# A change to a kernel

A Trainium2 kernel in raw Bass. Each change is traced through the code before it is run; then its result is given, and at the end why.

## The inputs

From the reference program:

~~~python
kernel_name = 'mk_seq_postln_d1_jaxref_r8_b0e0e8'
~~~

The reference program's inputs, by name, type and shape:

~~~text
L0_attn_x: float32 [16, 256, 256]
L0_attn_Wu: float32 [256, 256]
L0_attn_bu: float32 [256]
L0_attn_Wv: float32 [256, 256]
L0_attn_bv: float32 [256]
L0_attn_Wg1: float32 [64, 256]
L0_attn_bg1: float32 [64]
L0_attn_Wg2: float32 [256, 64]
L0_attn_bg2: float32 [256]
L0_attn_conv_w: float32 [256, 1, 3]
L0_attn_conv_b: float32 [256]
L0_ffn_w_gate_up: float32 [2048, 256]
L0_ffn_w_proj: float32 [256, 1024]
~~~

## The kernel

This version passes the check below. Parts that the changes do not touch are left out, as marked.

~~~python
from contextlib import ExitStack
import concourse.bass as bass
from concourse import mybir
ALU = mybir.AluOpType
ACT = mybir.ActivationFunctionType
AX_X = mybir.AxisListType.X
F32 = mybir.dt.float32
F32R = mybir.dt.float32r
BF16 = mybir.dt.bfloat16
F16 = mybir.dt.float16
ADD_ALL_MAX = bass.bass_isa.ReduceOp.max
P = 128
LN_EPS = 1e-5
RMS_EPS = 2.0 ** -23
GROUP = 64
ROUND = 1.5 * 2.0 ** 23
def linear_attention_ternary_ffn(nc, x, Wu, bu, Wv, bv, Wg1, bg1, Wg2, bg2, conv_w, conv_b,
                                 w_gate_up, w_proj, out):
    batches, L, D = x.shape
    R = Wu.shape[0]
    DH = Wg1.shape[0]
    H = w_proj.shape[1]
    UB = 2
    UT = UB * L
    UNITS = batches // UB
    KD, KR, KH = D // P, R // P, H // P
    TT = UT // P
    QP = 4
    QB = KH // QP
    PP = 2
    QCOL = 2 * QB * D
    QG = QCOL // GROUP
# ... lines 33 to 36 left out
    with ExitStack() as ctx:
        def sb(name, shape, dt=F32):
            return ctx.enter_context(nc.sbuf_tensor(name, shape, dt))
        def sem(name):
            return ctx.enter_context(nc.semaphore(name))
        ident = sb("ident", [P, P])
# ... lines 43 to 46 left out
        wu_nat = sb("wu_nat", [P, KR, D])
        wv_nat = sb("wv_nat", [P, KR, D])
        wg1_nat = sb("wg1_nat", [P, D])
        wg2_nat = sb("wg2_nat", [P, KR, 2, DH])
        bu_sb, bv_sb, bg2_sb = (sb(n, [P, KR]) for n in ("bu_sb", "bv_sb", "bg2_sb"))
        bg2_half = sb("bg2_half", [P, KR])
        bg1_sb = sb("bg1_sb", [P, 1])
        cw_sb = sb("cw_sb", [P, KD, 3])
        cw_mid = sb("cw_mid", [P, KD])
        cb_sb = sb("cb_sb", [P, KD])
        wuT_hi, wuT_lo = sb("wuT_hi", [P, KD, R], F32R), sb("wuT_lo", [P, KD, R], F32R)
        wvT_hi, wvT_lo = sb("wvT_hi", [P, KD, R], F32R), sb("wvT_lo", [P, KD, R], F32R)
        wg1T_hi, wg1T_lo = sb("wg1T_hi", [P, KD, P], F32R), sb("wg1T_lo", [P, KD, P], F32R)
        wg2T_hi, wg2T_lo = sb("wg2T_hi", [P, KR, P], F32R), sb("wg2T_lo", [P, KR, P], F32R)
        wgu_nat = sb("wgu_nat", [P, QP, 2 * QB, D])
        wp_nat = sb("wp_nat", [P, PP, H])
        w_bf = sb("w_bf", [P, QP + PP, QCOL], BF16)
        w_t = sb("w_t", [P, QP + PP, QCOL], BF16)
        w_sum = sb("w_sum", [P, QG])
        w_scale = sb("w_scale", [P, QP + PP, QG], BF16)
        w_rscale = sb("w_rscale", [P, QG])
        wguT = sb("wguT", [P, KD, 2 * H], BF16)
        wpT = sb("wpT", [P, KH, D], BF16)
        top = sb("top", [P, 4])
# ... lines 71 to 92 left out
        SQ = 4
# ... lines 94 to 101 left out
        ps_attn = ctx.enter_context(nc.psum_tensor("ps_attn", [P, 2, UT], F32))
        ps_gu = ctx.enter_context(nc.psum_tensor("ps_gu", [P, 2, 2, UT], F32))
        ps_down = ctx.enter_context(nc.psum_tensor("ps_down", [P, TT, D], F32))
        gu_pairs = [ps_gu[:, 0], ps_gu[:, 1], ps_down[:].rearrange("p (s a) d -> p s (a d)", s=2)]
        ps_ytok = ps_gu[:, 0].rearrange("p a b -> p (a b)").rearrange("p (t d) -> p t d", d=D)
        ps_x1T = ps_attn
        ps_ss = ps_gu[:, 1, 0, 0:2 * TT].rearrange("p (t e) -> p t e", e=2)
        ident_zero, ident_ready = sem("ident_zero"), sem("ident_ready")
        consts_dve, restart_ready, bias_ready = sem("consts_dve"), sem("restart_ready"), sem("bias_ready")
        x_in = [sem("x_in_even"), sem("x_in_odd")]
        w_small_in, wu_in, wv_in, wg_in, proj_in = (sem(n) for n in ("w_small_in", "wu_in", "wv_in", "wg_in", "proj_in"))
        gu_in = [sem(f"gu_in{q}") for q in range(QP)]
        wa_turned, wa_hi, wa_lo = sem("wa_turned"), sem("wa_hi"), sem("wa_lo")
        w_cast, w_chain, w_ternary, w_quant = (sem(n) for n in ("w_cast", "w_chain", "w_ternary", "w_quant"))
        pool_chain = sem("pool_chain")
        w_turned, w_evac = sem("w_turned"), sem("w_evac")
        scale_top, scale_all, alpha_ready = sem("scale_top"), sem("scale_all"), sem("alpha_ready")
        x_turned, x_copied, x_hi, x_lo = sem("x_turned"), sem("x_copied"), sem("x_hi"), sem("x_lo")
        conv_mid, conv_tap = sem("conv_mid"), sem("conv_tap")
        h1_mm, h1_relu, h1_hi, h1_lo = sem("h1_mm"), sem("h1_relu"), sem("h1_hi"), sem("h1_lo")
# ... lines 122 to 129 left out
        gu_mm, silu_made, h_made, h_hi, h_lo = (sem(n) for n in ("gu_mm", "silu_made", "h_made", "h_hi", "h_lo"))
        sq_made, sq_added, sqs_hi, sqs_lo = sem("sq_made"), sem("sq_added"), sem("sqs_hi"), sem("sqs_lo")
        ss_mm, down_mm, rms_based, rms_ready = sem("ss_mm"), sem("down_mm"), sem("rms_based"), sem("rms_ready")
        z_made, bn2_stats, bn2_mom, bn2_veps = sem("z_made"), sem("bn2_stats"), sem("bn2_mom"), sem("bn2_veps")
        bn2_rstd, bn2_shift, out_norm = sem("bn2_rstd"), sem("bn2_shift"), sem("out_norm")
        out_free = sem("out_free")
        def before(k):
            return k - 3 if k >= 3 else max(m for m in range(KH) if m % 3 == k % 3) - KH
        def later(u):
            return not isinstance(u, int) or u > 0
        block = ctx.enter_context(nc.Block())
        @block.sync
        def _(sp):
# ... lines 143 to 151 left out
            load_x(0, 0)
            sp.dma_start(wg1_nat[0:DH, :], Wg1).then_inc(wg_in, 16)
            sp.dma_start(wg1_nat[DH:P, :], Wg1).then_inc(wg_in, 16)
            for e in range(2):
                sp.dma_start(wg2_nat[:, :, e], Wg2.rearrange("(c p) h -> p c h", p=P)).then_inc(wg_in, 16)
# ... lines 157 to 170 left out
            sp.wait_ge(out_free, 16 * (UNITS + 1))
        @block.gpsimd
        def _(pool):
            nc.gpsimd.memset(ident[:], 0.0).then_inc(ident_zero, 1)
            nc.gpsimd.memset(ident_bf[:], 0.0).then_inc(ident_zero, 1)
            pool.wait_ge(ident_zero, 2)
            for m in (ident, ident_bf):
                nc.gpsimd.affine_select(out=m[:], in_=m[:], compare_op=ALU.not_equal, fill=1.0, base=0,
                                        pattern=[[-1, P]], channel_multiplier=1).then_inc(ident_ready, 1)
            def finish_weights(q, whole):
                pool.wait_ge(w_ternary, q + 1)
                if whole:
                    t = w_t[:, q].rearrange("p (g e) -> p g e", e=GROUP)
                    nc.gpsimd.tensor_tensor(t, t, w_scale[:, q].unsqueeze(2).to_broadcast([P, QG, GROUP]),
                                            ALU.mult).then_inc(pool_chain, 1)
                    pool.wait_ge(pool_chain, q + 1 + q - QP)
                nc.gpsimd.tensor_tensor(w_t[:, q], w_t[:, q], w_bf[:, q], ALU.subtract).then_inc(pool_chain, 1)
                pool.wait_ge(pool_chain, q + 1 + (q - QP + 1 if whole else 0))
                nc.gpsimd.tensor_tensor(w_bf[:, q], w_t[:, q], w_bf[:, q], ALU.add).then_inc(w_quant, 1)
            def ln1_root(j, c):
                pool.wait_ge(bn1_veps, 2 * j + c + 1)
                nc.gpsimd.tensor_tensor(rstd1[:], veps1[:], minus_half[:], ALU.pow).then_inc(bn1_rstd, 1)
            def ln2_root(j, c):
                pool.wait_ge(bn2_veps, 2 * j + c + 1)
                nc.gpsimd.tensor_tensor(rstd2[:], veps2[:], minus_half[:], ALU.pow).then_inc(bn2_rstd, 1)
            def rms_root(j, c):
                pool.wait_ge(rms_based, 2 * j + c + 1)
                nc.gpsimd.tensor_tensor(rms_inv[:], rms_base[:], minus_half[:], ALU.pow).then_inc(rms_ready, 1)
            def add_square(j, c, k):
# ... lines 200 to 205 left out
                first = sq[:, 0] if k == 1 else sq_sum[:]
                nc.gpsimd.tensor_tensor(sq_sum[:], first, sq[:, k % SQ], ALU.add).then_inc(sq_added, 1)
            def split_go(j, c):
                u = 2 * j + c
                pool.wait_ge(go_hi, KR * (u + 1))
                if later(u):
                    pool.wait_ge(uv_mm, u)
                nc.gpsimd.tensor_tensor(goT_lo[:, 1], goT[:, 1], goT_hi[:, 1].bitcast(F32),
                                        ALU.subtract).then_inc(go_lo_pool, 1)
            def first_part(j, c):
                if later(2 * j + c):
                    rms_root(j, c - 1)
                    ln2_root(j, c - 1)
                add_square(j, c, 1)
            def second_part(j, c, attn=True):
                add_square(j, c, 2)
                add_square(j, c, 3)
                if attn:
                    split_go(j, c + 1)
                for k in range(4, KH):
                    add_square(j, c, k)
                if attn:
                    ln1_root(j, c + 1)
            pool.wait_ge(consts_dve, 3)
            finish_weights(0, False)
            split_go(0, 0)
            finish_weights(1, False)
            ln1_root(0, 0)
            finish_weights(2, False)
            finish_weights(3, False)
            pool.wait_ge(scale_top, 1)
            nc.gpsimd.partition_all_reduce(top[:, 1:2], top[:, 0:1], P, ADD_ALL_MAX).then_inc(scale_all, 1)
            finish_weights(4, True)
            finish_weights(5, True)
            first_part(0, 0)
            with pool.Fori(0, UNITS // 2 - 1) as j:
# ... lines 242 to 250 left out
        def _(act):
            act.dma_start(wu_nat[:], Wu.rearrange("(c p) d -> p c d", p=P)).then_inc(wu_in, 16)
            act.dma_start(wv_nat[:], Wv.rearrange("(c p) d -> p c d", p=P)).then_inc(wv_in, 16)
            small = [(bu_sb[:], bu.rearrange("(c p) -> p c", p=P)), (bv_sb[:], bv.rearrange("(c p) -> p c", p=P)),
                     (bg2_sb[:], bg2.rearrange("(c p) -> p c", p=P)), (cb_sb[:], conv_b.rearrange("(c p) -> p c", p=P)),
                     (cw_sb[:], conv_w.rearrange("(c p) o k -> p c (o k)", p=P)),
                     (bg1_sb[0:DH, :], bg1.rearrange("(p o) -> p o", o=1)),
                     (bg1_sb[DH:P, :], bg1.rearrange("(p o) -> p o", o=1))]
            with nc.allow_non_contiguous_dma(reason="a few small vectors, one value per partition"):
                for dst, src in small:
                    act.dma_start(dst, src).then_inc(w_small_in, 16)
            def attn_weights():
                act.wait_ge(wa_turned, 1)
                for n, dst in enumerate((wuT_hi, wvT_hi)):
                    nc.scalar.activation(dst[:], ps_gu[:, 0, n].rearrange("p (k r) -> p k r", k=KD), ACT.Copy).then_inc(wa_hi, 1)
                act.wait_ge(wa_turned, 2)
                for n, dst in enumerate((wg1T_hi, wg2T_hi)):
                    nc.scalar.activation(dst[:], ps_gu[:, 1, 0, n * 2 * P:(n + 1) * 2 * P].rearrange("p (k r) -> p k r", k=KD),
                                         ACT.Copy).then_inc(wa_hi, 1)
            def cast_weights(q):
                src = wgu_nat[:, q].rearrange("p b d -> p (b d)") if q < QP else wp_nat[:, q - QP]
                if q < QP:
                    act.wait_ge(gu_in[q], 32)
                else:
                    act.wait_ge(proj_in, 16)
                nc.scalar.activation(w_bf[:, q], src, ACT.Copy).then_inc(w_cast, 1)
            def evacuate_gate_up(q):
                act.wait_ge(w_turned, q + 1)
                bank = ps_gu[:, q // 2, q % 2].bitcast(BF16)
                for k in range(KD):
                    src = bank.rearrange("p (k s m) -> p k s m", k=KD, s=2)[:, k]
                    dst = wguT[:, k].rearrange("p (s q m) -> p s q m", s=2, q=QP)[:, :, q]
                    nc.scalar.activation(dst, src, ACT.Copy).then_inc(w_evac, 1)
            def evacuate_proj(q):
                act.wait_ge(w_turned, QP + q + 1)
                src = ps_down[:, 2 * q:2 * q + 2].rearrange("p a b -> p (a b)").bitcast(BF16)
                nc.scalar.activation(wpT[:, :, q * P:(q + 1) * P], src.rearrange("p (k m) -> p k m", k=KH),
                                     ACT.Copy).then_inc(w_evac, 1)
            def copy_x(j, c):
                u = 2 * j + c
                act.wait_ge(x_turned, u + 1)
                if later(u):
                    act.wait_ge(x_lo, u)
                    act.wait_ge(conv_tap, 2 * KD * u)
                nc.scalar.activation(xT[:], ps_attn[:], ACT.Copy).then_inc(x_copied, 1)
            def round_x(j, c):
                u = 2 * j + c
                act.wait_ge(x_copied, u + 1)
                if later(u):
                    act.wait_ge(v_mm, u)
                nc.scalar.activation(xT_hi[:], xT[:], ACT.Copy).then_inc(x_hi, 1)
            def conv_middle(j, c):
                u = 2 * j + c
                if later(u):
                    act.wait_ge(y_made, u)
                else:
                    act.wait_ge(bias_ready, 2)
                for k in range(KD):
                    nc.scalar.activation(convT[:, k], xT[:, k], ACT.Identity, bias=cb_sb[:, k:k + 1],
                                         scale=cw_mid[:, k:k + 1]).then_inc(conv_mid, 1)
            def relu_h1(j, c):
                u = 2 * j + c
                act.wait_ge(h1_mm, u + 1)
                if later(u):
                    act.wait_ge(h1_lo, u)
                nc.scalar.activation(h1[:], ps_attn[:, 0], ACT.Relu, bias=bg1_sb[:, 0:1]).then_inc(h1_relu, 1)
                act.wait_ge(h1_relu, u + 1)
                if later(u):
                    act.wait_ge(gate_mm, u)
                nc.scalar.activation(h1_parts[:], h1[:], ACT.Copy).then_inc(h1_hi, 1)
            def tanh_gates(j, c):
                u = 2 * j + c
                act.wait_ge(gate_mm, u + 1)
                if later(u):
                    act.wait_ge(vg_made, KR * u)
                for m in range(KR):
                    nc.scalar.activation(gateT[:, m], ps_attn[:, m], ACT.Tanh, bias=bg2_half[:, m:m + 1],
                                         scale=0.5).then_inc(gate_tanh, 1)
# ... lines 329 to 341 left out
            def round_x1(j, c):
                u = 2 * j + c
                act.wait_ge(x1_turned, u + 1)
                if later(u):
                    act.wait_ge(gu_mm, KH * u)
                nc.scalar.activation(x1T_hi[:], ps_x1T[:], ACT.Copy).then_inc(x1_hi, 1)
            def silu_gate(j, c, k):
                u = 2 * j + c
                act.wait_ge(gu_mm, KH * u + k + 1)
                if k >= 3 or later(u):
                    act.wait_ge(h_made, KH * u + before(k) + 1)
                nc.scalar.activation(silu[:, k % 3], gu_pairs[k % 3][:, 0], ACT.Silu).then_inc(silu_made, 1)
            def round_h(j, c, k):
                u = 2 * j + c
                act.wait_ge(h_made, KH * u + k + 1)
                if k == 0 and later(u):
                    act.wait_ge(down_mm, TT * u)
                nc.scalar.activation(hT_hi[:, k], hT[:, k % 3], ACT.Copy).then_inc(h_hi, 1)
                if k >= SQ:
                    act.wait_ge(sq_added, (KH - 1) * u + max(1, k - SQ))
                elif k == 0 and later(u):
                    act.wait_ge(sq_added, (KH - 1) * u)
                nc.scalar.activation(sq[:, k % SQ], hT[:, k % 3], ACT.Square, scale=2.0 ** -9).then_inc(sq_made, 1)
# ... lines 365 to 375 left out
            def first_part(j, c, attn=True):
                if attn:
                    relu_h1(j, c + 1)
                silu_gate(j, c, 0)
                silu_gate(j, c, 1)
                round_h(j, c, 0)
                if attn:
                    tanh_gates(j, c + 1)
                silu_gate(j, c, 2)
                round_h(j, c, 1)
                if later(2 * j + c):
                    normalize2(j, c - 1)
            def second_part(j, c, attn=True, ahead=True):
                round_h(j, c, 2)
                silu_gate(j, c, 3)
                silu_gate(j, c, 4)
                round_h(j, c, 3)
                if attn:
                    round_go(j, c + 1)
                silu_gate(j, c, 5)
                round_h(j, c, 4)
                silu_gate(j, c, 6)
                round_h(j, c, 5)
                round_h(j, c, 6)
                silu_gate(j, c, 7)
                round_h(j, c, 7)
                if ahead:
                    copy_x(j, c + 2)
                if attn:
                    normalize1(j, c + 1)
                round_square_sum(j, c)
                if ahead:
                    round_x(j, c + 2)
                if attn:
                    round_x1(j, c + 1)
                if ahead:
                    conv_middle(j, c + 2)
            attn_weights()
            copy_x(0, 0)
            round_x(0, 0)
            conv_middle(0, 0)
            cast_weights(0)
            cast_weights(1)
            relu_h1(0, 0)
            tanh_gates(0, 0)
            cast_weights(2)
            cast_weights(3)
            round_go(0, 0)
            cast_weights(QP)
            cast_weights(QP + 1)
            copy_x(0, 1)
            normalize1(0, 0)
            round_x(0, 1)
            round_x1(0, 0)
            conv_middle(0, 1)
            for q in range(QP):
                evacuate_gate_up(q)
            for q in range(PP):
                evacuate_proj(q)
            first_part(0, 0)
            with act.Fori(0, UNITS // 2 - 1) as j:
                for c in range(2):
                    second_part(j, c)
# ... lines 439 to 444 left out
        def _(dve):
            nc.vector.memset(minus_half[:], -0.5).then_inc(consts_dve, 1)
            nc.vector.memset(ones_h[:], 1.0).then_inc(consts_dve, 1)
            nc.vector.memset(restart[:], 1.0).then_inc(consts_dve, 1)
            dve.wait_ge(consts_dve, 3)
            nc.vector.memset(restart[:].rearrange("p (s l) -> p s l", l=L)[:, :, 0:1], 0.0).then_inc(out_free, 16)
            dve.wait_ge(w_small_in, 16 * 7)
            nc.vector.tensor_scalar(cw_mid[:], cw_sb[:, :, 1], 1.0, None, ALU.add).then_inc(bias_ready, 1)
            nc.vector.tensor_scalar(bg2_half[:], bg2_sb[:], 0.5, None, ALU.mult).then_inc(bias_ready, 1)
            def attn_weights():
                parts = [(wuT_hi, wuT_lo, ps_gu[:, 0, 0]), (wvT_hi, wvT_lo, ps_gu[:, 0, 1]),
                         (wg1T_hi, wg1T_lo, ps_gu[:, 1, 0, 0:2 * P]), (wg2T_hi, wg2T_lo, ps_gu[:, 1, 0, 2 * P:4 * P])]
                for n, (hi, lo, ps) in enumerate(parts):
                    dve.wait_ge(wa_hi, n + 1 if n < 2 else 4)
                    nc.vector.tensor_tensor(lo[:], ps.rearrange("p (k r) -> p k r", k=KD), hi[:].bitcast(F32),
                                            ALU.subtract).then_inc(wa_lo, 1)
            chained = [0]
            def link(instruction):
                chained[0] += 1
                instruction.then_inc(w_chain, 1)
                dve.wait_ge(w_chain, chained[0])
            def quantize(q):
                dve.wait_ge(w_cast, q + 1)
                w = w_bf[:, q].rearrange("p (g e) -> p g e", e=GROUP)
                t = w_t[:, q].rearrange("p (g e) -> p g e", e=GROUP)
                link(nc.vector.tensor_reduce(w_sum[:], w, AX_X, ALU.add, apply_absolute_value=True))
                link(nc.vector.tensor_scalar(w_scale[:, q], w_sum[:], 1.0 / GROUP, 1e-8, ALU.mult, ALU.max))
                link(nc.vector.reciprocal(w_rscale[:], w_scale[:, q]))
                link(nc.vector.tensor_tensor(t, w, w_rscale[:].unsqueeze(2).to_broadcast([P, QG, GROUP]), ALU.mult))
                link(nc.vector.tensor_scalar(w_t[:, q], w_t[:, q], -1.0, 1.0, ALU.max, ALU.min))
                rounded = nc.vector.tensor_scalar(w_t[:, q], w_t[:, q], ROUND, ROUND, ALU.add, ALU.subtract)
                if q >= QP:
                    rounded.then_inc(w_ternary, 1)
                else:
                    link(rounded)
                    nc.vector.tensor_tensor(t, t, w_scale[:, q].unsqueeze(2).to_broadcast([P, QG, GROUP]),
                                            ALU.mult).then_inc(w_ternary, 1)
            def hidden_scale():
                nc.vector.tensor_reduce(top[:, 0:1], w_scale[:, 0:QP].rearrange("p q g -> p (q g)"), AX_X,
                                        ALU.max).then_inc(scale_top, 1)
                dve.wait_ge(scale_all, 1)
                link(nc.vector.tensor_tensor(top[:, 2:3], top[:, 1:2], top[:, 1:2], ALU.mult))
                link(nc.vector.reciprocal(top[:, 3:4], top[:, 2:3]))
                link(nc.vector.tensor_scalar(alpha[:], top[:, 3:4], 2.0 ** 15 / (2 * D) ** 2, None, ALU.mult))
                link(nc.vector.tensor_tensor(top[:, 2:3], alpha[:], alpha[:], ALU.mult))
                nc.vector.tensor_scalar(alpha_eps[:], top[:, 2:3], RMS_EPS, None, ALU.mult).then_inc(alpha_ready, 1)
                dve.wait_ge(alpha_ready, 1)
            def split_x(j, c):
                u = 2 * j + c
                dve.wait_ge(x_hi, u + 1)
                if later(u):
                    dve.wait_ge(v_mm, u)
                nc.vector.tensor_tensor(xT_lo[:], xT[:], xT_hi[:].bitcast(F32), ALU.subtract).then_inc(x_lo, 1)
            def conv_taps(j, c, tap):
                u = 2 * j + c
                to, of = (slice(1, L), slice(0, L - 1)) if tap == 0 else (slice(0, L - 1), slice(1, L))
                if tap == 0:
                    dve.wait_ge(conv_mid, KD * (u + 1))
                else:
                    dve.wait_ge(conv_tap, KD * (2 * u + 1))
                for k in range(KD):
                    acc = convT[:, k].rearrange("p (b l) -> p b l", b=UB)[:, :, to]
                    src = xT[:, k].rearrange("p (b l) -> p b l", b=UB)[:, :, of]
                    nc.vector.scalar_tensor_tensor(acc, src, cw_sb[:, k, tap:tap + 1], acc, ALU.mult,
                                                   ALU.add).then_inc(conv_tap, 1)
            def split_h1(j, c):
                u = 2 * j + c
                dve.wait_ge(h1_hi, u + 1)
                nc.vector.tensor_tensor(h1_parts[DH:P, :], h1[DH:P, :], h1_parts[DH:P, :].bitcast(F32),
                                        ALU.subtract).then_inc(h1_lo, 1)
            def gates(j, c):
                u = 2 * j + c
                dve.wait_ge(gate_tanh, KR * (u + 1))
                nc.vector.tensor_scalar(gateT[:], gateT[:], 1.0, None, ALU.add).then_inc(gate_ready, 1)
            def gate_u(j, c):
                u = 2 * j + c
                dve.wait_ge(gate_ready, u + 1)
                dve.wait_ge(u_mm, u + 1)
                for m in range(KR):
                    nc.vector.scalar_tensor_tensor(ugT[:, m], ps_attn[:, m], bu_sb[:, m:m + 1], gateT[:, m],
                                                   ALU.add, ALU.mult).then_inc(ug_made, 1)
                dve.wait_ge(ug_made, KR * (u + 1))
                nc.vector.tensor_tensor_scan(cumT[:].rearrange("p m t -> p (m t)"), restart[:],
                                             ugT[:].rearrange("p m t -> p (m t)"), 0.0, ALU.mult,
                                             ALU.add).then_inc(cum_made, 1)
# ... lines 530 to 541 left out
            def split_go(j, c):
                u = 2 * j + c
                dve.wait_ge(go_hi, KR * u + 1)
                if later(u):
                    dve.wait_ge(uv_mm, u)
                nc.vector.tensor_tensor(goT_lo[:, 0], goT[:, 0], goT_hi[:, 0].bitcast(F32),
                                        ALU.subtract).then_inc(go_lo_dve, 1)
# ... lines 549 to 574 left out
            def shift_y(j, c):
                dve.wait_ge(bn1_rstd, 2 * j + c + 1)
                nc.vector.scalar_tensor_tensor(shift1[:], mom1[:, 0], -0.5, rstd1[:], ALU.mult,
                                               ALU.mult).then_inc(bn1_shift, 1)
            def split_x1(j, c):
                u = 2 * j + c
                dve.wait_ge(x1_hi, u + 1)
                if later(u):
                    dve.wait_ge(gu_mm, KH * u)
                nc.vector.tensor_tensor(x1T_lo[:], ps_x1T[:], x1T_hi[:], ALU.subtract).then_inc(x1_lo, 1)
            def make_h(j, c, k):
                u = 2 * j + c
                dve.wait_ge(silu_made, KH * u + k + 1)
                if k >= 3 or later(u):
                    dve.wait_ge(sq_made, KH * u + before(k) + 1)
                    dve.wait_ge(h_lo, KH * u + before(k) + 1)
                nc.vector.scalar_tensor_tensor(hT[:, k % 3], gu_pairs[k % 3][:, 1], alpha[:, 0:1], silu[:, k % 3],
                                               ALU.mult, ALU.mult).then_inc(h_made, 1)
            def split_h(j, c, k):
                u = 2 * j + c
                dve.wait_ge(h_hi, KH * u + k + 1)
                if k == 0 and later(u):
                    dve.wait_ge(down_mm, TT * u)
                nc.vector.tensor_tensor(hT_lo[:, k], hT[:, k % 3], hT_hi[:, k], ALU.subtract).then_inc(h_lo, 1)
# ... lines 599 to 624 left out
            def first_part(j, c, attn=True):
                previous = later(2 * j + c)
                if previous:
                    rms_under_root(j, c - 1)
                    add_ffn(j, c - 1)
                if attn:
                    split_h1(j, c + 1)
                make_h(j, c, 0)
                if previous:
                    stats_z(j, c - 1)
                make_h(j, c, 1)
                split_h(j, c, 0)
                if attn:
                    gates(j, c + 1)
                if previous:
                    shift_z(j, c - 1)
                make_h(j, c, 2)
                split_h(j, c, 1)
                if attn:
                    gate_u(j, c + 1)
            def second_part(j, c, attn=True, ahead=True):
                split_h(j, c, 2)
                make_h(j, c, 3)
                if attn:
                    conv_taps(j, c + 1, 0)
                    gate_v(j, c + 1)
                make_h(j, c, 4)
                split_h(j, c, 3)
                if attn:
                    split_go(j, c + 1)
                make_h(j, c, 5)
                split_h(j, c, 4)
                make_h(j, c, 6)
                split_h(j, c, 5)
                if attn:
                    conv_taps(j, c + 1, 2)
                split_h(j, c, 6)
                if attn:
                    add_conv(j, c + 1)
                make_h(j, c, 7)
                split_h(j, c, 7)
                if attn:
                    stats_y(j, c + 1)
                    shift_y(j, c + 1)
                split_square_sum(j, c)
                if ahead:
                    split_x(j, c + 2)
                if attn:
                    split_x1(j, c + 1)
            attn_weights()
            split_x(0, 0)
            conv_taps(0, 0, 0)
            conv_taps(0, 0, 2)
            quantize(0)
            split_h1(0, 0)
            gates(0, 0)
            gate_u(0, 0)
            quantize(1)
            gate_v(0, 0)
            split_go(0, 0)
            quantize(2)
            add_conv(0, 0)
            stats_y(0, 0)
            quantize(3)
            shift_y(0, 0)
            hidden_scale()
            split_x(0, 1)
            split_x1(0, 0)
            quantize(QP)
            quantize(QP + 1)
            first_part(0, 0)
            with dve.Fori(0, UNITS // 2 - 1) as j:
                for c in range(2):
                    second_part(j, c)
# ... lines 699 to 705 left out
            shift_z(0, UNITS - 1)
        @block.tensor
        def _(pe):
            def attn_weights():
                pe.wait_ge(ident_ready, 2)
                for n, (loaded, nat) in enumerate(((wu_in, wu_nat), (wv_in, wv_nat))):
                    pe.wait_ge(loaded, 16)
                    for k in range(KD):
                        for m in range(KR):
                            last = nc.tensor.transpose(ps_gu[:, 0, n, k * R + m * P:k * R + (m + 1) * P],
                                                       nat[:, m, k * P:(k + 1) * P], ident[:])
                last.then_inc(wa_turned, 1)
                pe.wait_ge(wg_in, 64)
                for k in range(KD):
                    nc.tensor.transpose(ps_gu[:, 1, 0, k * P:(k + 1) * P], wg1_nat[:, k * P:(k + 1) * P], ident[:])
                for m in range(KR):
                    last = nc.tensor.transpose(ps_gu[:, 1, 0, (2 + m) * P:(3 + m) * P],
                                               wg2_nat[:, m].rearrange("p e h -> p (e h)"), ident[:])
                last.then_inc(wa_turned, 1)
            def turn_gate_up(q):
                pe.wait_ge(w_quant, q + 1)
                if q == 0:
                    pe.wait_ge(wa_lo, 4)
                bank = ps_gu[:, q // 2, q % 2].bitcast(BF16)
                for k in range(KD):
                    for b in range(2 * QB):
                        at = (k * 2 * QB + b) * P
                        last = nc.tensor.transpose(bank[:, at:at + P],
                                                   w_bf[:, q, b * D + k * P:b * D + (k + 1) * P], ident_bf[:])
                last.then_inc(w_turned, 1)
            def turn_proj(q):
                pe.wait_ge(w_quant, QP + q + 1)
                bank = ps_down[:, 2 * q:2 * q + 2].rearrange("p a b -> p (a b)").bitcast(BF16)
                for k in range(KH):
                    last = nc.tensor.transpose(bank[:, k * P:(k + 1) * P], w_bf[:, QP + q, k * P:(k + 1) * P], ident_bf[:])
                last.then_inc(w_turned, 1)
            def turn_x(j, c):
                u = 2 * j + c
                pe.wait_ge(x_in[c % 2], 16 * (j + c // 2 + 1))
                if later(u):
                    pe.wait_ge(y_made, u)
                for k in range(KD):
                    for t in range(TT):
                        last = nc.tensor.transpose(ps_attn[:, k, t * P:(t + 1) * P],
                                                   x_tok[:, c % 2, t, k * P:(k + 1) * P], ident[:])
                last.then_inc(x_turned, 1)
            def three_products(dst, w_hi, w_lo, a_hi, a_lo, kk, m):
                n = 0
                for k in range(kk):
# ... lines 755 to 758 left out
                return last
            def h1_products(j, c):
                u = 2 * j + c
                pe.wait_ge(x_lo, u + 1)
                if later(u):
                    pe.wait_ge(x1_lo, u)
                three_products(ps_attn[:, 0], wg1T_hi, wg1T_lo, xT_hi, xT_lo, KD, 0).then_inc(h1_mm, 1)
            def gate_products(j, c):
                u = 2 * j + c
                pe.wait_ge(h1_lo, u + 1)
                for m in range(KR):
                    nc.tensor.matmul(ps_attn[:, m], wg2T_hi[:, m], h1_parts[:], start=True, stop=False)
                    last = nc.tensor.matmul(ps_attn[:, m], wg2T_lo[:, m], h1_parts[:], start=False, stop=True)
                last.then_inc(gate_mm, 1)
            def u_products(j, c):
                u = 2 * j + c
                pe.wait_ge(gate_tanh, KR * (u + 1))
                for m in range(KR):
                    last = three_products(ps_attn[:, m], wuT_hi, wuT_lo, xT_hi, xT_lo, KD, m)
                last.then_inc(u_mm, 1)
# ... lines 779 to 801 left out
            def turn_x1(j, c, ahead=True):
                u = 2 * j + c
                if ahead:
                    pe.wait_ge(x_copied, u + 2)
                pe.wait_ge(x1_norm, TT * (u + 1))
                for k in range(KD):
                    for t in range(TT):
                        last = nc.tensor.transpose(ps_x1T[:, k, t * P:(t + 1) * P],
                                                   x1_tok[:, c % 2, t, k * P:(k + 1) * P], ident[:])
                last.then_inc(x1_turned, 1)
            def gate_up(j, c, k):
                u = 2 * j + c
                if k == 0:
                    pe.wait_ge(x1_lo, u + 1)
                elif k >= 3:
                    pe.wait_ge(h_made, KH * u + before(k) + 1)
                elif later(u) and k == 1:
                    pe.wait_ge(rms_based, u)
                elif later(u):
                    pe.wait_ge(z_made, TT * u)
                for s in range(2):
                    n = 0
                    for kd in range(KD):
                        for a in (x1T_hi, x1T_lo):
                            last = nc.tensor.matmul(gu_pairs[k % 3][:, s], wguT[:, kd, s * H + k * P:s * H + (k + 1) * P],
                                                    a[:, kd], start=(n == 0), stop=(n == 2 * KD - 1))
                            n += 1
                last.then_inc(gu_mm, 1)
# ... lines 830 to 848 left out
            def first_part(j, c, attn=True):
                if attn:
                    h1_products(j, c + 1)
                gate_up(j, c, 0)
                gate_up(j, c, 1)
                if attn:
                    gate_products(j, c + 1)
                gate_up(j, c, 2)
                if attn:
                    u_products(j, c + 1)
            def second_part(j, c, attn=True, ahead=True):
                gate_up(j, c, 3)
                if attn:
                    v_products(j, c + 1)
                for k in range(4, KH - 1):
                    gate_up(j, c, k)
                if attn:
                    uv_products(j, c + 1)
                gate_up(j, c, KH - 1)
                if attn:
                    turn_y(j, c + 1)
                if ahead:
                    turn_x(j, c + 2)
                down(j, c, 0)
                down(j, c, 1)
                down(j, c, 2)
                if attn:
                    turn_x1(j, c + 1, ahead)
                down(j, c, 3)
                square_sums(j, c)
            attn_weights()
            turn_x(0, 0)
            pe.wait_ge(wa_lo, 4)
            pe.wait_ge(x_copied, 1)
            h1_products(0, 0)
            gate_products(0, 0)
            u_products(0, 0)
            v_products(0, 0)
            uv_products(0, 0)
            turn_y(0, 0)
            turn_x(0, 1)
            turn_x1(0, 0)
            for q in range(QP):
                turn_gate_up(q)
            for q in range(PP):
                turn_proj(q)
            pe.wait_ge(w_evac, KD * QP + PP)
            pe.wait_ge(consts_dve, 3)
            first_part(0, 0)
            with pe.Fori(0, UNITS // 2 - 1) as j:
                for c in range(2):
                    second_part(j, c)
# ... lines 901 to 904 left out
_INS = ['L0_attn_x', 'L0_attn_Wu', 'L0_attn_bu', 'L0_attn_Wv', 'L0_attn_bv', 'L0_attn_Wg1', 'L0_attn_bg1',
        'L0_attn_Wg2', 'L0_attn_bg2', 'L0_attn_conv_w', 'L0_attn_conv_b', 'L0_ffn_w_gate_up', 'L0_ffn_w_proj']
def kernel(**inputs):
# ... lines 908 to 913 left out
    for name in _INS:
        a = _np.ascontiguousarray(inputs[name])
        arrays[f"in_{name}"] = a
        args.append(nc.dram_tensor(f"in_{name}", a.shape, _mybir.dt.from_np(a.dtype), kind="ExternalInput").ap())
    shape = inputs["L0_attn_x"].shape
    out = nc.dram_tensor("out_0_dram", shape, _mybir.dt.float32, kind="ExternalOutput").ap()
# ... lines 920 to 923 left out
~~~

## The check

Each version is built for the chip and then run in the instruction-level simulator with its race detector on. The run must end, and the outputs must be finite and agree with the reference within bounds. A version can fail by a data race, a semaphore race, a deadlock, NaN or inf, wrong values, a read of memory that it has not written, or a refusal by the build. The simulator fills memory that was never written with NaN and refuses most reads of bytes that still belong to an earlier tile. The race detector takes semaphore waits and drains, with what follows from them, as order. Queue order serves between TensorE's matmuls and transposes, except in the row-tile case below; on another engine it does not order a compute instruction's write after an earlier compute instruction's read, whatever the distance. It also counts as data races, when nothing orders them, two engines on one PSUM bank and 32-partition quadrant, reads included; two matmuls from different row tiles of one tiling mode into one bank and quadrant; and two Pool instructions in which different Q7 cores both read or both write the same 16 partitions, the cores being counted from each operand's start partition. A wait on an engine's compute instruction covers its earlier compute instructions. Most reads of SBUF or PSUM bytes last written under another tensor's name are refused, padding included.

## Change 1, to the kernel above

~~~diff
--- before.py
+++ after.py
@@ -64,7 +64,7 @@
         w_t = sb("w_t", [P, QP + PP, QCOL], BF16)
         w_sum = sb("w_sum", [P, QG])
         w_scale = sb("w_scale", [P, QP + PP, QG], BF16)
-        w_rscale = sb("w_rscale", [P, QG])
+        w_rscale = sb("w_rscale", [P, QP + PP, QG])
         wguT = sb("wguT", [P, KD, 2 * H], BF16)
         wpT = sb("wpT", [P, KH, D], BF16)
         top = sb("top", [P, 4])
@@ -105,6 +105,7 @@
         gu_pairs = [ps_gu[:, 0], ps_gu[:, 1], ps_down[:].rearrange("p (s a) d -> p s (a d)", s=2)]
         ps_ytok = ps_gu[:, 0].rearrange("p a b -> p (a b)").rearrange("p (t d) -> p t d", d=D)
         ps_x1T = ps_attn
+        w_banks = [ps_gu[:, 1, 0], ps_gu[:, 1, 1], gu_pairs[2][:, 0], gu_pairs[2][:, 1], ps_gu[:, 0, 0], ps_gu[:, 0, 1]]
         ps_ss = ps_gu[:, 1, 0, 0:2 * TT].rearrange("p (t e) -> p t e", e=2)
         ident_zero, ident_ready = sem("ident_zero"), sem("ident_ready")
         consts_dve, restart_ready, bias_ready = sem("consts_dve"), sem("restart_ready"), sem("bias_ready")
@@ -133,6 +134,11 @@
         z_made, bn2_stats, bn2_mom, bn2_veps = sem("z_made"), sem("bn2_stats"), sem("bn2_mom"), sem("bn2_veps")
         bn2_rstd, bn2_shift, out_norm = sem("bn2_rstd"), sem("bn2_shift"), sem("out_norm")
         out_free = sem("out_free")
+        def turned(bank, at):
+            return bank[:, at:at + 2 * P].rearrange("p (k r) -> p k r", k=KD)
+        wa_parts = [[((wg1T_hi, wg1T_lo), turned(ps_gu[:, 1, 0], 0)), ((wg2T_hi, wg2T_lo), turned(ps_gu[:, 1, 0], 2 * P))],
+                    [((wuT_hi, wuT_lo), ps_gu[:, 0, 0].rearrange("p (k r) -> p k r", k=KD))],
+                    [((wvT_hi, wvT_lo), ps_gu[:, 0, 1].rearrange("p (k r) -> p k r", k=KD))]]
         def before(k):
             return k - 3 if k >= 3 else max(m for m in range(KH) if m % 3 == k % 3) - KH
         def later(u):
@@ -171,6 +177,14 @@
             sp.wait_ge(out_free, 16 * (UNITS + 1))
         @block.gpsimd
         def _(pool):
+            small = [(bu_sb[:], bu.rearrange("(c p) -> p c", p=P)), (bv_sb[:], bv.rearrange("(c p) -> p c", p=P)),
+                     (bg2_sb[:], bg2.rearrange("(c p) -> p c", p=P)), (cb_sb[:], conv_b.rearrange("(c p) -> p c", p=P)),
+                     (cw_sb[:], conv_w.rearrange("(c p) o k -> p c (o k)", p=P)),
+                     (bg1_sb[0:DH, :], bg1.rearrange("(p o) -> p o", o=1)),
+                     (bg1_sb[DH:P, :], bg1.rearrange("(p o) -> p o", o=1))]
+            with nc.allow_non_contiguous_dma(reason="a few small vectors, one value per partition"):
+                for dst, src in small:
+                    pool.dma_start(dst, src).then_inc(w_small_in, 16)
             nc.gpsimd.memset(ident[:], 0.0).then_inc(ident_zero, 1)
             nc.gpsimd.memset(ident_bf[:], 0.0).then_inc(ident_zero, 1)
             pool.wait_ge(ident_zero, 2)
@@ -228,13 +242,13 @@
                     ln1_root(j, c + 1)
             pool.wait_ge(consts_dve, 3)
             finish_weights(0, False)
+            finish_weights(1, False)
             split_go(0, 0)
-            finish_weights(1, False)
-            ln1_root(0, 0)
-            finish_weights(2, False)
-            finish_weights(3, False)
             pool.wait_ge(scale_top, 1)
             nc.gpsimd.partition_all_reduce(top[:, 1:2], top[:, 0:1], P, ADD_ALL_MAX).then_inc(scale_all, 1)
+            finish_weights(2, False)
+            ln1_root(0, 0)
+            finish_weights(3, False)
             finish_weights(4, True)
             finish_weights(5, True)
             first_part(0, 0)
@@ -251,22 +265,10 @@
         def _(act):
             act.dma_start(wu_nat[:], Wu.rearrange("(c p) d -> p c d", p=P)).then_inc(wu_in, 16)
             act.dma_start(wv_nat[:], Wv.rearrange("(c p) d -> p c d", p=P)).then_inc(wv_in, 16)
-            small = [(bu_sb[:], bu.rearrange("(c p) -> p c", p=P)), (bv_sb[:], bv.rearrange("(c p) -> p c", p=P)),
-                     (bg2_sb[:], bg2.rearrange("(c p) -> p c", p=P)), (cb_sb[:], conv_b.rearrange("(c p) -> p c", p=P)),
-                     (cw_sb[:], conv_w.rearrange("(c p) o k -> p c (o k)", p=P)),
-                     (bg1_sb[0:DH, :], bg1.rearrange("(p o) -> p o", o=1)),
-                     (bg1_sb[DH:P, :], bg1.rearrange("(p o) -> p o", o=1))]
-            with nc.allow_non_contiguous_dma(reason="a few small vectors, one value per partition"):
-                for dst, src in small:
-                    act.dma_start(dst, src).then_inc(w_small_in, 16)
-            def attn_weights():
-                act.wait_ge(wa_turned, 1)
-                for n, dst in enumerate((wuT_hi, wvT_hi)):
-                    nc.scalar.activation(dst[:], ps_gu[:, 0, n].rearrange("p (k r) -> p k r", k=KD), ACT.Copy).then_inc(wa_hi, 1)
-                act.wait_ge(wa_turned, 2)
-                for n, dst in enumerate((wg1T_hi, wg2T_hi)):
-                    nc.scalar.activation(dst[:], ps_gu[:, 1, 0, n * 2 * P:(n + 1) * 2 * P].rearrange("p (k r) -> p k r", k=KD),
-                                         ACT.Copy).then_inc(wa_hi, 1)
+            def round_weights(n):
+                act.wait_ge(wa_turned, n + 1)
+                for dst, src in wa_parts[n]:
+                    nc.scalar.activation(dst[0][:], src, ACT.Copy).then_inc(wa_hi, 1)
             def cast_weights(q):
                 src = wgu_nat[:, q].rearrange("p b d -> p (b d)") if q < QP else wp_nat[:, q - QP]
                 if q < QP:
@@ -276,14 +278,14 @@
                 nc.scalar.activation(w_bf[:, q], src, ACT.Copy).then_inc(w_cast, 1)
             def evacuate_gate_up(q):
                 act.wait_ge(w_turned, q + 1)
-                bank = ps_gu[:, q // 2, q % 2].bitcast(BF16)
+                bank = w_banks[q].bitcast(BF16)
                 for k in range(KD):
                     src = bank.rearrange("p (k s m) -> p k s m", k=KD, s=2)[:, k]
                     dst = wguT[:, k].rearrange("p (s q m) -> p s q m", s=2, q=QP)[:, :, q]
                     nc.scalar.activation(dst, src, ACT.Copy).then_inc(w_evac, 1)
             def evacuate_proj(q):
                 act.wait_ge(w_turned, QP + q + 1)
-                src = ps_down[:, 2 * q:2 * q + 2].rearrange("p a b -> p (a b)").bitcast(BF16)
+                src = w_banks[QP + q].bitcast(BF16)
                 nc.scalar.activation(wpT[:, :, q * P:(q + 1) * P], src.rearrange("p (k m) -> p k m", k=KH),
                                      ACT.Copy).then_inc(w_evac, 1)
             def copy_x(j, c):
@@ -410,29 +412,40 @@
                     round_x1(j, c + 1)
                 if ahead:
                     conv_middle(j, c + 2)
-            attn_weights()
+            round_weights(0)
             copy_x(0, 0)
             round_x(0, 0)
+            round_weights(1)
+            round_weights(2)
+            cast_weights(0)
+            act.wait_ge(w_small_in, 16 * 7)
+            relu_h1(0, 0)
+            cast_weights(1)
             conv_middle(0, 0)
-            cast_weights(0)
-            cast_weights(1)
-            relu_h1(0, 0)
             tanh_gates(0, 0)
-            cast_weights(2)
-            cast_weights(3)
+            for q in range(2, QP):
+                cast_weights(q)
             round_go(0, 0)
             cast_weights(QP)
             cast_weights(QP + 1)
+            evacuate_gate_up(0)
+            evacuate_gate_up(1)
             copy_x(0, 1)
+            round_x(0, 1)
             normalize1(0, 0)
-            round_x(0, 1)
             round_x1(0, 0)
             conv_middle(0, 1)
-            for q in range(QP):
-                evacuate_gate_up(q)
+            relu_h1(0, 1)
+            silu_gate(0, 0, 0)
+            silu_gate(0, 0, 1)
+            round_h(0, 0, 0)
+            tanh_gates(0, 1)
+            evacuate_gate_up(2)
+            evacuate_gate_up(3)
+            silu_gate(0, 0, 2)
+            round_h(0, 0, 1)
             for q in range(PP):
                 evacuate_proj(q)
-            first_part(0, 0)
             with act.Fori(0, UNITS // 2 - 1) as j:
                 for c in range(2):
                     second_part(j, c)
@@ -448,29 +461,29 @@
             nc.vector.memset(restart[:], 1.0).then_inc(consts_dve, 1)
             dve.wait_ge(consts_dve, 3)
             nc.vector.memset(restart[:].rearrange("p (s l) -> p s l", l=L)[:, :, 0:1], 0.0).then_inc(out_free, 16)
-            dve.wait_ge(w_small_in, 16 * 7)
-            nc.vector.tensor_scalar(cw_mid[:], cw_sb[:, :, 1], 1.0, None, ALU.add).then_inc(bias_ready, 1)
-            nc.vector.tensor_scalar(bg2_half[:], bg2_sb[:], 0.5, None, ALU.mult).then_inc(bias_ready, 1)
-            def attn_weights():
-                parts = [(wuT_hi, wuT_lo, ps_gu[:, 0, 0]), (wvT_hi, wvT_lo, ps_gu[:, 0, 1]),
-                         (wg1T_hi, wg1T_lo, ps_gu[:, 1, 0, 0:2 * P]), (wg2T_hi, wg2T_lo, ps_gu[:, 1, 0, 2 * P:4 * P])]
-                for n, (hi, lo, ps) in enumerate(parts):
-                    dve.wait_ge(wa_hi, n + 1 if n < 2 else 4)
-                    nc.vector.tensor_tensor(lo[:], ps.rearrange("p (k r) -> p k r", k=KD), hi[:].bitcast(F32),
-                                            ALU.subtract).then_inc(wa_lo, 1)
+            def split_weights(n):
+                dve.wait_ge(wa_hi, (2, 3, 4)[n])
+                for dst, src in wa_parts[n]:
+                    nc.vector.tensor_tensor(dst[1][:], src, dst[0][:].bitcast(F32), ALU.subtract).then_inc(wa_lo, 1)
+            def bias_forms():
+                dve.wait_ge(w_small_in, 16 * 7)
+                nc.vector.tensor_scalar(cw_mid[:], cw_sb[:, :, 1], 1.0, None, ALU.add).then_inc(bias_ready, 1)
+                nc.vector.tensor_scalar(bg2_half[:], bg2_sb[:], 0.5, None, ALU.mult).then_inc(bias_ready, 1)
             chained = [0]
             def link(instruction):
                 chained[0] += 1
                 instruction.then_inc(w_chain, 1)
                 dve.wait_ge(w_chain, chained[0])
-            def quantize(q):
+            def group_scales(q):
                 dve.wait_ge(w_cast, q + 1)
                 w = w_bf[:, q].rearrange("p (g e) -> p g e", e=GROUP)
-                t = w_t[:, q].rearrange("p (g e) -> p g e", e=GROUP)
                 link(nc.vector.tensor_reduce(w_sum[:], w, AX_X, ALU.add, apply_absolute_value=True))
                 link(nc.vector.tensor_scalar(w_scale[:, q], w_sum[:], 1.0 / GROUP, 1e-8, ALU.mult, ALU.max))
-                link(nc.vector.reciprocal(w_rscale[:], w_scale[:, q]))
-                link(nc.vector.tensor_tensor(t, w, w_rscale[:].unsqueeze(2).to_broadcast([P, QG, GROUP]), ALU.mult))
+                link(nc.vector.reciprocal(w_rscale[:, q], w_scale[:, q]))
+            def ternary(q):
+                w = w_bf[:, q].rearrange("p (g e) -> p g e", e=GROUP)
+                t = w_t[:, q].rearrange("p (g e) -> p g e", e=GROUP)
+                link(nc.vector.tensor_tensor(t, w, w_rscale[:, q].unsqueeze(2).to_broadcast([P, QG, GROUP]), ALU.mult))
                 link(nc.vector.tensor_scalar(w_t[:, q], w_t[:, q], -1.0, 1.0, ALU.max, ALU.min))
                 rounded = nc.vector.tensor_scalar(w_t[:, q], w_t[:, q], ROUND, ROUND, ALU.add, ALU.subtract)
                 if q >= QP:
@@ -480,8 +493,6 @@
                     nc.vector.tensor_tensor(t, t, w_scale[:, q].unsqueeze(2).to_broadcast([P, QG, GROUP]),
                                             ALU.mult).then_inc(w_ternary, 1)
             def hidden_scale():
-                nc.vector.tensor_reduce(top[:, 0:1], w_scale[:, 0:QP].rearrange("p q g -> p (q g)"), AX_X,
-                                        ALU.max).then_inc(scale_top, 1)
                 dve.wait_ge(scale_all, 1)
                 link(nc.vector.tensor_tensor(top[:, 2:3], top[:, 1:2], top[:, 1:2], ALU.mult))
                 link(nc.vector.reciprocal(top[:, 3:4], top[:, 2:3]))
@@ -671,28 +682,46 @@
                     split_x(j, c + 2)
                 if attn:
                     split_x1(j, c + 1)
-            attn_weights()
+            split_weights(0)
             split_x(0, 0)
+            split_weights(1)
+            split_weights(2)
+            bias_forms()
+            group_scales(0)
+            split_h1(0, 0)
+            ternary(0)
+            gates(0, 0)
             conv_taps(0, 0, 0)
-            conv_taps(0, 0, 2)
-            quantize(0)
-            split_h1(0, 0)
-            gates(0, 0)
             gate_u(0, 0)
-            quantize(1)
+            group_scales(1)
+            ternary(1)
             gate_v(0, 0)
             split_go(0, 0)
-            quantize(2)
+            conv_taps(0, 0, 2)
+            group_scales(2)
+            group_scales(3)
+            nc.vector.tensor_reduce(top[:, 0:1], w_scale[:, 0:QP].rearrange("p q g -> p (q g)"), AX_X,
+                                    ALU.max).then_inc(scale_top, 1)
             add_conv(0, 0)
+            ternary(2)
             stats_y(0, 0)
-            quantize(3)
+            hidden_scale()
             shift_y(0, 0)
-            hidden_scale()
             split_x(0, 1)
+            ternary(3)
             split_x1(0, 0)
-            quantize(QP)
-            quantize(QP + 1)
-            first_part(0, 0)
+            group_scales(4)
+            ternary(4)
+            split_h1(0, 1)
+            make_h(0, 0, 0)
+            make_h(0, 0, 1)
+            split_h(0, 0, 0)
+            gates(0, 1)
+            group_scales(5)
+            ternary(5)
+            gate_u(0, 1)
+            make_h(0, 0, 2)
+            split_h(0, 0, 1)
             with dve.Fori(0, UNITS // 2 - 1) as j:
                 for c in range(2):
                     second_part(j, c)
@@ -706,15 +735,8 @@
             shift_z(0, UNITS - 1)
         @block.tensor
         def _(pe):
-            def attn_weights():
+            def turn_attn_weights():
                 pe.wait_ge(ident_ready, 2)
-                for n, (loaded, nat) in enumerate(((wu_in, wu_nat), (wv_in, wv_nat))):
-                    pe.wait_ge(loaded, 16)
-                    for k in range(KD):
-                        for m in range(KR):
-                            last = nc.tensor.transpose(ps_gu[:, 0, n, k * R + m * P:k * R + (m + 1) * P],
-                                                       nat[:, m, k * P:(k + 1) * P], ident[:])
-                last.then_inc(wa_turned, 1)
                 pe.wait_ge(wg_in, 64)
                 for k in range(KD):
                     nc.tensor.transpose(ps_gu[:, 1, 0, k * P:(k + 1) * P], wg1_nat[:, k * P:(k + 1) * P], ident[:])
@@ -722,11 +744,17 @@
                     last = nc.tensor.transpose(ps_gu[:, 1, 0, (2 + m) * P:(3 + m) * P],
                                                wg2_nat[:, m].rearrange("p e h -> p (e h)"), ident[:])
                 last.then_inc(wa_turned, 1)
+                turn_x(0, 0)
+                for n, (loaded, nat) in enumerate(((wu_in, wu_nat), (wv_in, wv_nat))):
+                    pe.wait_ge(loaded, 16)
+                    for k in range(KD):
+                        for m in range(KR):
+                            last = nc.tensor.transpose(ps_gu[:, 0, n, k * R + m * P:k * R + (m + 1) * P],
+                                                       nat[:, m, k * P:(k + 1) * P], ident[:])
+                    last.then_inc(wa_turned, 1)
             def turn_gate_up(q):
                 pe.wait_ge(w_quant, q + 1)
-                if q == 0:
-                    pe.wait_ge(wa_lo, 4)
-                bank = ps_gu[:, q // 2, q % 2].bitcast(BF16)
+                bank = w_banks[q].bitcast(BF16)
                 for k in range(KD):
                     for b in range(2 * QB):
                         at = (k * 2 * QB + b) * P
@@ -735,7 +763,7 @@
                 last.then_inc(w_turned, 1)
             def turn_proj(q):
                 pe.wait_ge(w_quant, QP + q + 1)
-                bank = ps_down[:, 2 * q:2 * q + 2].rearrange("p a b -> p (a b)").bitcast(BF16)
+                bank = w_banks[QP + q].bitcast(BF16)
                 for k in range(KH):
                     last = nc.tensor.transpose(bank[:, k * P:(k + 1) * P], w_bf[:, QP + q, k * P:(k + 1) * P], ident_bf[:])
                 last.then_inc(w_turned, 1)
@@ -876,25 +904,34 @@
                     turn_x1(j, c + 1, ahead)
                 down(j, c, 3)
                 square_sums(j, c)
-            attn_weights()
-            turn_x(0, 0)
-            pe.wait_ge(wa_lo, 4)
-            pe.wait_ge(x_copied, 1)
+            turn_attn_weights()
+            pe.wait_ge(wa_lo, 2)
             h1_products(0, 0)
             gate_products(0, 0)
+            pe.wait_ge(wa_lo, 4)
             u_products(0, 0)
             v_products(0, 0)
+            turn_gate_up(0)
             uv_products(0, 0)
+            turn_gate_up(1)
             turn_y(0, 0)
             turn_x(0, 1)
             turn_x1(0, 0)
-            for q in range(QP):
-                turn_gate_up(q)
+            pe.wait_ge(w_evac, KD * 2)
+            pe.wait_ge(consts_dve, 3)
+            h1_products(0, 1)
+            gate_up(0, 0, 0)
+            gate_up(0, 0, 1)
+            gate_products(0, 1)
+            turn_gate_up(2)
+            turn_gate_up(3)
+            u_products(0, 1)
+            pe.wait_ge(w_evac, KD * QP)
+            gate_up(0, 0, 2)
+            pe.wait_ge(h_made, 1)
             for q in range(PP):
                 turn_proj(q)
             pe.wait_ge(w_evac, KD * QP + PP)
-            pe.wait_ge(consts_dve, 3)
-            first_part(0, 0)
             with pe.Fori(0, UNITS // 2 - 1) as j:
                 for c in range(2):
                     second_part(j, c)
~~~

### Trace

1. Inventory of the diff, in order.
- `w_rscale` grows from `[P, QG]` to `[P, QP + PP, QG]`.
- `w_banks` names six PSUM banks: gu(1,0), gu(1,1), both halves of `ps_down`, gu(0,0), gu(0,1). `turned` and `wa_parts` list the attention weights in the order wg1+wg2, wu, wv.
- Pool: takes the seven small DMAs (`w_small_in`); `finish_weights(1)` moves ahead of `split_go`, and the all-reduce ahead of `finish_weights(2)`.
- ACT: `round_weights(n)` replaces `attn_weights`; evacuations read `w_banks`; the prologue unrolls `first_part(0, 0)` among evacuations, with a new `w_small_in` wait.
- DVE: `split_weights`, `bias_forms`, `group_scales`/`ternary` in place of `quantize`; the `scale_top` reduce moves out of `hidden_scale`; the prologue is reordered.
- PE: transposes in order wg, x, wu, wv; new waits on `wa_lo`, `w_evac` and `h_made`; weight turns placed between products; removed waits are `wa_lo` 4 in `turn_gate_up`, and `x_copied` 1.

2. Shapes. `down(j, c, 3)` and the bank layout fit D=256, KD=KR=2, UT=512, TT=4, KH=8, QB=2, QCOL=1024, QG=16. A turned block is 1024 bf16 = 2 KiB, one bank. `gu_pairs[2][:, 0]` is [P,512] fp32, so its bitcast holds 1024 bf16. `w_rscale` grows by 320 bytes a partition; a space total cannot be formed from the printed lines, and the growth is small. `turned(ps_gu[:, 1, 0], 2 * P)` covers columns 256 to 511, where `(2 + m) * P` puts wg2. The shapes agree with the `_hi` tiles.

3. Do the `wa_hi` and `wa_lo` counts still match the reordered weights? ACT increments `wa_hi` to 2 (wg1, wg2), 3 (wu), 4 (wv); DVE waits `(2, 3, 4)[n]`. DVE raises `wa_lo` to 2, 3, 4. PE waits `wa_lo` 2 before `h1_products`/`gate_products`, which use only wg1 and wg2, and 4 before `u_products`. Banks: DVE reads gu(1,0) after both ACT reads of it; DVE on gu(0,0) meets ACT on gu(0,1), another bank. The counts agree.

4. Removed `pe.wait_ge(x_copied, 1)`: can `h1_products(0, 0)` overwrite `ps_attn[:, 0]` before ACT's copy? It waits `x_lo` 1; `split_x` waits `x_hi` 1; `round_x` waits `x_copied` 1. The order follows through that chain.

5. Removed `wa_lo` 4 in `turn_gate_up(0)`: it writes gu(1,0), read earlier by ACT and DVE. PE has already passed `pe.wait_ge(wa_lo, 4)` ahead of `u_products`. The same wait covers `turn_y`, which writes `ps_ytok`, gu(0,*).

6. Small vectors. Who reads them before 112? ACT's `relu_h1` uses `bg1_sb` after the new `act.wait_ge(w_small_in, 16 * 7)`. `conv_middle` waits `bias_ready` 2 and precedes `tanh_gates`, so `cw_mid`, `cb_sb` and `bg2_half` are ready. DVE waits in `bias_forms` before `conv_taps` and `gate_u`. All seven DMAs come from one queue, and only the full 112 is awaited, as the Trainium skill's DMA page asks in saying intermediate values prove nothing.

7. Split quantization. `group_scales(2)` and `(3)` both use `w_sum`; each step goes through `link`, whose wait retires it before the next. `w_rscale[:, q]` now has its own slot and is linked before `ternary(q)`. The `scale_top` reduce reads `w_scale[:, 0:QP]` after the links of 0 to 3. Is `top` safe? The reduce writes column 0, Pool column 1 after `scale_top`, and `hidden_scale` columns 2 and 3 after `scale_all`. Yes.

8. Pool counts: `finish_weights` still runs 0 to 5. `pool_chain` is 4 after q=3; q=4 waits 5 then 6; q=5 waits 7 then 8. These equal the increments. `w_ternary` also rises in order.

9. Bank reuse for weights.
- `gate_up(0, 0, 1)` overwrites gu(1,*) where q=0,1 were turned: PE waits `w_evac` KD*2 = 4, evacuations 0 and 1.
- `gate_up(0, 0, 2)` overwrites `ps_down`: PE waits `w_evac` 8.
- `turn_proj` overwrites gu(0,*) with gate_up 0's result still to be consumed by ACT (silu) and DVE (make_h). `pe.wait_ge(h_made, 1)`: `make_h(0,0,0)` waits `silu_made` 1, so both reads are finished.
- `gate_up(3)` writes gu(0,*) after `w_evac` 10.
- `gate_up(0, 0, 0)` after normalization: it needs `x1_lo` 1, which follows `x1_turned`, which follows `x1_norm` TT. The unseen normalize1 and stats_y are the readers of `ps_ytok`; their own waits are left out.

10. Are the needed columns of `wguT` ready? Quarter q fills columns 256q to 256q+255 of each half s. k=0,1 need q=0; k=2 needs q=1: `w_evac` 4 covers both. Evacuations 2 and 3 write other columns, and `w_turned` 3 comes after PE's gate_up 0 and 1 anyway. k≥4 run after 10.

11. Deadlock, walked across queues. PE: turn_gate_up(0) needs `w_quant` 1, from Pool's finish(0), from DVE's ternary(0), from `w_cast` 1. turn_gate_up(1) needs ternary(1), which precedes `gate_v`. Pool `split_go` waits `go_hi` 2, from ACT's `round_go`, ahead of every evacuation. Pool then waits `scale_top`, which needs casts 2 and 3, before `round_go` on ACT. `add_conv` needs uv, fed by both `split_go` calls. `hidden_scale` needs the all-reduce, before finish(2). `shift_y` needs `ln1_root`, behind finish(2), whose ternary(2) precedes `stats_y`. No cycle to here.

12. Second half. ACT evac 0 and 1 precede `copy_x(0, 1)`, which needs `conv_tap` 4 (taps 0 and 2 are done) and turn_x(0,1). PE `h1_products(0, 1)` needs `x_lo` 2 and `x1_lo` 1; DVE does `split_x(0, 1)`, ternary(3), `split_x1`. `gate_products(0, 1)` needs `h1_lo` 2, ahead of `make_h` on DVE. turn 2 and 3 need ternary 2 and 3, already done. `gates(0, 1)` needs `tanh_gates(0, 1)`, before evac 2. `gate_u(0, 1)` needs `u_mm` 2, after turn 3, which does not wait for ternary 5. `make_h` 2 needs silu 2, after evac 3 and `w_evac` 8. turn_proj needs ternary 4 and 5, issued before `make_h` 2. ACT's `round_h` 1 precedes evac_proj, so Pool's `add_square` can be fed. Everything advances.

13. Same-engine hazards. The scan reads `restart` after `ug_made`, whose wait covers the earlier memset. `copy_x(0, 1)` overwrites `xT` after `x_lo` 1 and `conv_tap` 4, which imply that ACT's earlier reads are done. `relu_h1(0, 1)` waits `h1_lo` 1 and `gate_mm` 1. `conv_middle(0, 1)` waits `y_made` 1. The moved `conv_taps(0, 0, 2)` still waits `conv_tap` 2 itself, and add_conv's waits are left out.

14. Weighing. No printed line gives a fault. The riskiest new access is `turn_proj` into gu(0,*) between gate_up 0 and gate_up 3, closed by `pe.wait_ge(h_made, 1)` and the final `w_evac` wait. The remaining risk lies in the omitted bodies, such as a wait in uv_products or stats_y that leaned on the old order. The forecast is that the version passes.

Verdict before the run: it passes the check (chance of passing: 83 in 100).

### Result

The version passed the check.

## Why change 1 passed

A near version failed with a data race:

~~~text
RaceCondition: Single-core race (core 0)
READ(bg1_sb) without proper synchronization with prior op WRITE(bg1_sb) that updates w_small_in to 96, but this READ only waited on w_small_in >= 0. The prior op is SDMA packets on SWDGE queue 0 (qPoolDynamic) engines 0,1,2,3,4,5,6,7,8,9,10,11,12,13,14,15 (#5 on engine 0).
Prior Instruction I-134 :  PL DMACopy out=[dt.float32@bg1_sb_set:[[1, 64], [1, 1]]] in=[dt.float32@in_L0_attn_bg1_set:[[1, 64], [1, 1]]] queue=qPoolDynamic mode=Copy oob_is_err=True cce_op=AluOpType.bypass single_packet=False ant_dge_precooked=False  update:S[w_small_in]+=16
[cut]
~~~

From that version to this one:

~~~diff
--- before.py
+++ after.py
@@ -419,4 +419,5 @@
             round_weights(2)
             cast_weights(0)
+            act.wait_ge(w_small_in, 16 * 7)
             relu_h1(0, 0)
             cast_weights(1)
~~~

The easiest place to break is the first read of the biases. The change moves the seven small loads to Pool's queue and puts `relu_h1(0, 0)` ahead of `conv_middle(0, 0)`. `relu_h1` takes `bias=bg1_sb[:, 0:1]` and itself waits only on `h1_mm`. That chain passes through `wa_lo` and `x_lo`, both raised by DVE before `bias_forms()`, so none of it implies the loads.

The added `act.wait_ge(w_small_in, 16 * 7)` closes this: 112 is the whole count of seven loads at 16 each. In the earlier kernel `conv_middle(0, 0)` came first on ACT, and its `bias_ready` wait followed DVE's own wait for 112.

The near version differs by this one line. Its message names a READ of `bg1_sb` that "only waited on w_small_in >= 0" after I-134, the sixth load, which brings the semaphore to 96 and writes the first 64 values. The reading instruction is cut from the message; `relu_h1(0, 0)` is likely.

The deciding rule is in the check and on the Trainium skill's DMA page: a load is ordered before its reader by a wait for its full completion count, and here nothing else ahead of `relu_h1(0, 0)` orders it. ACT's later reads follow the same wait, and `bias_ready` orders the derived `cw_mid` and `bg2_half`: `conv_middle` waits for 2 of it before `tanh_gates`. DVE's printed reads of the small vectors follow its own wait for 112 in `bias_forms`.

On a chip. No chip run of this version is shown, and a pass in the simulator leaves that open.

The trace in hindsight. The forecast was right. Step 6 decided it: it asked who reads the small vectors before 112 and closed `bg1_sb` with the new ACT wait, the very line the near version lacks. Step 14 named another access, `turn_proj` into gu(0,*), as the riskiest; step 9 had closed that one soundly. Step 2 inferred its shapes; step 9 left the `ps_ytok` readers open, step 11 took `add_conv`'s need of uv from unseen bodies, and step 13 left `add_conv`'s waits open. The pass settles those doubts for the simulator only.

To carry over. When loads move to another queue and a reader is hoisted above the instruction whose wait covered them, follow the reader's own waits back to the load's full semaphore count.
